# A change to a kernel

A Trainium2 kernel in raw Bass. Each change is traced through the code before it is run; then its result is given, and at the end why.

## The inputs

From the reference program:

~~~python
kernel_name = 'mk_gnn_resnorm_d1_gnn_r8_6ab0a4'
_drawn_inputs = setup_inputs
def setup_inputs(seed: int=0):
    np.random.seed(seed)
    _w = jnp.asarray
    def _rec_inputs():
        import jax
        import jax.numpy as jnp
        _gk = jax.random.key(seed)
        x = -0.0005121 + 1.001 * jax.random.normal(jax.random.fold_in(_gk, 1), (6250, 64), jnp.float32)
        src = jax.random.randint(jax.random.fold_in(_gk, 2), (200000,), 0, 6250, jnp.int32)
        dst = jax.random.randint(jax.random.fold_in(_gk, 3), (200000,), 0, 6250, jnp.int32)
        _o = jnp.argsort(dst, stable=True)
        src = src[_o]
        dst = dst[_o]
        return (x, src, dst)
    x, src, dst = _rec_inputs()
    def _L0_gnn_setup():
        import jax, jax.numpy as jnp
        import numpy as np
        N_NODES = 6250
        N_EDGES = 100000
        IN_CH = 64
        HID = 128
        OUT_CH = 64
        BN_EPS = 1e-05
        key = jax.random.key(seed)
        k = jax.random.split(key, 6)
        x = jax.random.normal(k[0], (N_NODES, IN_CH), dtype=jnp.float32)
        edge_index = jax.random.randint(k[1], (2, N_EDGES), 0, N_NODES, dtype=jnp.int64)
        gamma = jnp.ones((IN_CH,), dtype=jnp.float32)
        beta = jnp.zeros((IN_CH,), dtype=jnp.float32)
        W1 = jax.random.normal(k[2], (2 * IN_CH, HID), dtype=jnp.float32) * 0.05
        b1 = jnp.zeros((HID,), dtype=jnp.float32)
        W2 = jax.random.normal(k[3], (HID, OUT_CH), dtype=jnp.float32) * 0.05
        b2 = jnp.zeros((OUT_CH,), dtype=jnp.float32)
        return {'x': x, 'edge_index': edge_index, 'gamma': gamma, 'beta': beta, 'W1': W1, 'b1': b1, 'W2': W2, 'b2': b2}
    _L0_gnn_all = _L0_gnn_setup()
    _L0_gnn_in = {k: v for k, v in _L0_gnn_all.items() if k in ('gamma', 'beta', 'W1', 'b1', 'W2', 'b2')}
    del _L0_gnn_all
    return {'x': x, 'src': src, 'dst': dst, 'L0_gnn_gamma': _L0_gnn_in['gamma'], 'L0_gnn_beta': _L0_gnn_in['beta'], 'L0_gnn_W1': _L0_gnn_in['W1'], 'L0_gnn_b1': _L0_gnn_in['b1'], 'L0_gnn_W2': _L0_gnn_in['W2'], 'L0_gnn_b2': _L0_gnn_in['b2']}
def setup_inputs(seed=0):
    import zlib
    import numpy as np
    out = dict(_drawn_inputs(seed))
    spreads = {'L0_gnn_gamma': (1.0, 0.2),
     'L0_gnn_beta': (0.0, 0.504),
     'L0_gnn_b1': (0.0, 0.1),
     'L0_gnn_b2': (0.0, 0.1)}
    factors = {}
    for name, (base, spread) in spreads.items():
        noise = np.random.default_rng([zlib.crc32(name.encode()), seed]).standard_normal(out[name].shape)
        drawn = base * np.exp(spread * noise) if base else spread * noise
        out[name] = jnp.asarray(drawn.astype(out[name].dtype))
    for name, factor in factors.items():
        out[name] = (out[name] * factor).astype(out[name].dtype)
    return out
~~~

## The kernel

This version passes the check below. Parts that the changes do not touch are left out, as marked.

~~~python
import concourse.bass as bass
import concourse.mybir as mybir
import numpy as np
from contextlib import ExitStack
def edge_conv_program(nc, x, src, dst, gamma, beta, W1, b1, W2, b2, out):
    f32, i32, bf16 = mybir.dt.float32, mybir.dt.int32, mybir.dt.bfloat16
    ALU, ACT, AX = mybir.AluOpType, mybir.ActivationFunctionType, mybir.AxisListType
    P = 128
    N, C = x.shape
    E = src.shape[0]
    HID = W1.shape[1]
    C1 = C + 1
    TG = 4
    GE = TG * P
    WI = 2
    WE = WI * GE
    SL = 42
    NPC = 3
    SR = SL * NPC
    WB = 7
    NI = -(-E // (2 * WE)) * WI
    NW = -(-(NI // WI) // WB) * WB
    NI = NW * WI
    S = NW * WE
    BASE = (0, E - S)
    TILES = S // P
    SB = 112
# ... lines 28 to 33 stand in the diff
    REST = 8
    NX = 12
    NS = 4
    LB = NW - WB
    GROUPS = [(w, w + WB) for w in range(0, LB, WB)] + [(LB, NW - 2), (NW - 2, NW)]
    ROWS = 64 + SL
    SCALE = -(2.0 ** 112)
    EPS = 1e-5
# ... lines 42 to 48 stand in the diff
    for k in range(NI):
        if tiles == (len(picked) + 1) * TN:
            picked.append(k + 1)
        want = total * max(k - 1, 0) // (NI - REST) - tiles
        want = max(0, min(want, 8, (len(picked) + 1) * TN - tiles, total - tiles))
# ... lines 54 to 71 left out
    a_dram = nc.dram_tensor("a_dram", [N + SL, NPC, HID], bf16, kind="Internal").ap()
    xp_dram = nc.dram_tensor("xp_dram", [N + SL, C], f32, kind="Internal").ap()
    ctx = ExitStack()
    with ctx:
        def sb(name, shape, dt=f32):
            return ctx.enter_context(nc.sbuf_tensor(name, shape, dt))
        def pb(name, shape, dt=f32):
            return ctx.enter_context(nc.psum_tensor(name, shape, dt))
        def sem(name):
            return ctx.enter_context(nc.semaphore(name))
        ident = sb("ident", [P, P])
        ones = sb("ones", [P, P])
        eps_col = sb("eps_col", [P, 1])
# ... lines 85 to 88 left out
        slot_rep = sb("slot_rep", [1, SR])
        slot_key = sb("slot_key", [P, 1])
# ... lines 91 to 94 left out
        dst_r = sb("dst_r", [NW, 2, WE + 2], i32)
        win_key = sb("win_key", [NW, 2])
        win_pick = sb("win_pick", [NW, 2])
# ... lines 98 to 103 left out
        first_f = sb("first_f", [1, 2, NW + 1])
# ... lines 105 to 109 left out
        tail_far = sb("tail_far", [P, WB])
        xtab = sb("xtab", [P, NPC, TN, C], bf16)
# ... lines 112 to 120 stand in the diff
        bias1 = sb("bias1", [HID, 1])
        b2b = sb("b2b", [P, C])
        gam = sb("gam", [P, 1])
        bet = sb("bet", [P, 1])
        bn = sb("bn", [P, 6])
        oh = sb("oh", [P, NOH, 2 * GE], bf16)
        node0 = sb("node0", [P, 1])
        minus_key = sb("minus_key", [P, 1])
        xs = sb("xs", [P, NX, TG, 2, C])
        kb = sb("kb", [P, NS, 2 * WE], bf16)
        rb = sb("rb", [P, NS, WE], bf16)
        aw = sb("aw", [SR, NS, 2, HID], bf16)
        hid = sb("hid", [HID, 2, 2, GE])
# ... lines 134 to 139 left out
        best = sb("best", [P, 1 + N])
# ... lines 141 to 148 left out
        nrm = sb("nrm", [P, 5])
        yblk = sb("yblk", [P, C])
# ... lines 151 to 172 stand in the diff
        ps_acc = pb("ps_acc", [P, GE])
        ps_g = pb("ps_g", [P, GE])
        ps_r = pb("ps_r", [P, GE])
        ps_k = pb("ps_k", [P, GE])
        acc_v = ps_acc[0:ROWS, 0:WB * C1].rearrange("p (w c) -> p w c", c=C1)
# ... lines 178 to 203 stand in the diff
        order_ready, order_ps, flag_ready = sem("order_ready"), sem("order_ps"), sem("flag_ready")
# ... lines 205 to 211 stand in the diff
        key_in = [sem(f"key_in{s}") for s in range(NS)]
        rst_in = [sem(f"rst_in{s}") for s in range(NS)]
        aw_in = [sem(f"aw_in{s}") for s in range(NS)]
        xwin_in = sem("xwin_in")
        src_b_in, node_key_ready, node_ps = sem("src_b_in"), sem("node_key_ready"), sem("node_ps")
        oh_ready, segment_ps = sem("oh_ready"), sem("segment_ps")
# ... lines 218 to 223 left out
        end_step, end_sq, end_std, xwin_used = sem("end_step"), sem("end_sq"), sem("end_std"), sem("xwin_used")
        y_ready, y_out, tail_out = sem("y_ready"), sem("y_out"), sem("tail_out")
        g_in, g_pair_in, g_x_ps, g_x_sb = sem("g_in"), sem("g_pair_in"), sem("g_x_ps"), sem("g_x_sb")
        g_hid_ps, g_hid_sb, g_msg_ps, g_msg = sem("g_hid_ps"), sem("g_hid_sb"), sem("g_msg_ps"), sem("g_msg")
        g_col, g_merged, g_block, g_acc_ps, g_acc_sb = sem("g_col"), sem("g_merged"), sem("g_block"), sem("g_acc_ps"), sem("g_acc_sb")
        g_step, g_sq, g_std, g_x_in, g_y, g_out = sem("g_step"), sem("g_sq"), sem("g_std"), sem("g_x_in"), sem("g_y"), sem("g_out")
# ... lines 230 to 235 stand in the diff
            if N % P:
                body(N // P, N - P)
        def edge_tiles(eng, body):
            with eng.Fori(0, E // P) as i:
                body(i, i * P)
            if E % P:
                body(E // P, E - P)
        @block.sync
        def _(sp):
# ... lines 245 to 253 stand in the diff
            sp.dma_start(dst_r[97:NW, 0, :], overlapped(dst, 97 * WE - 1, NW - 97, WE + 2, WE)).then_inc(dst_in, 16)
            sp.dma_start(dst_r[0:96, 1, :], overlapped(dst, E - S - 1, 96, WE + 2, WE)).then_inc(dst_in, 16)
            sp.dma_start(dst_r[96:NW - 1, 1, :], overlapped(dst, E - S + 96 * WE - 1, NW - 97, WE + 2, WE)).then_inc(dst_in, 16)
            sp.dma_start(dst_r[NW - 1:NW, 1, 0:WE + 1], overlapped(dst, E - WE - 1, 1, WE + 1, WE)).then_inc(dst_in, 16)
# ... lines 258 to 260 left out
            def load_src(m):
                if m > 0:
                    sp.wait_ge(node_key_ready, m)
                for h in range(2):
                    e0 = BASE[h] + picked[m] * GE
# ... lines 266 to 271 left out
            sp.wait_ge(reset_ready, 1)
            sp.dma_start(reset_dram, reset[:, :, :].rearrange("w h e -> w (h e)")).then_inc(keys_out, 16)
# ... lines 274 to 285 stand in the diff
            sp.dma_start(xp_dram[xw:N, :], x[xw:N, :]).then_inc(xp_out, 16)
            sp.wait_ge(flag_ready, 1)
            windowed = sp.value_load(in_order[0:1, 0:1], min_val=0, max_val=1)
            def starts(ap, last):
# ... lines 290 to 309 left out
            def store_nodes(b):
                sp.wait_ge(y_ready, b + 1)
                for w in range(b * WB, (b + 1) * WB):
                    if w > 0:
                        sp.wait_ge(y_out, 32 * w)
                    firsts = starts(first_o[0:1, :, w], N - SL)
# ... lines 316 to 326 stand in the diff
                sp.wait_ge(xp_out, 48)
                load_nodes(0)
                segment = 2
                for w in range(NW):
# ... lines 331 to 340 left out
                sp.wait_ge(tail_out, 16 * WB)
# ... lines 342 to 349 stand in the diff
                    sp.wait_ge(g_y, b + 1)
                    sp.dma_start(out[bass.ds(first, P), :], yblk[:, :]).then_inc(g_out, 16)
                node_blocks(sp, node_block)
                sp.wait_ge(g_out, 16 + 16 * -(-N // P))
# ... lines 354 to 408 left out
        def _(act):
            act.wait_ge(pads_ready, 3)
            act.dma_start(first_a[:, 0, :], bass.AP(tensor=dst.tensor, offset=0, ap=[[0, 1], [WE, NW + 1], [1, 1]]),
                          allow_slow_non_contiguous=True).then_inc(win_in, 16)
            act.dma_start(first_a[:, 1, 0:NW], bass.AP(tensor=dst.tensor, offset=E - S, ap=[[0, 1], [WE, NW], [1, 1]]),
                          allow_slow_non_contiguous=True).then_inc(win_in, 16)
            for h in range(2):
# ... lines 416 to 463 stand in the diff
                    act.wait_ge(node_ps, m)
# ... lines 465 to 471 stand in the diff
            windowed = act.value_load(in_order[0:1, 0:1], min_val=0, max_val=1)
            with act.If(windowed == 1):
                def window_onehot(k):
                    w, i = divmod(k, WI)
                    s = w % NS
# ... lines 477 to 502 left out
                for k in range(NI + 2):
# ... lines 504 to 517 left out
                    if k < NI:
# ... lines 519 to 521 left out
                        for h in range(2):
# ... lines 523 to 528 stand in the diff
                        node_keys(segment)
# ... lines 530 to 557 left out
        def _(dve):
            done = [0]
            def chain(ins):
                done[0] += 1
                ins.then_inc(dve_step, 1)
                dve.wait_ge(dve_step, done[0])
# ... lines 564 to 577 left out
            dve.memset(runmax[:, 1, GE - 1:GE], SCALE).then_inc(ones_ready, 1)
            dve.memset(xwin[:, :, :], 0.0).then_inc(zeros_ready, 1)
            dve.memset(xs[:, 0, :, 1, :], 0.0).then_inc(zeros_ready, 1)
            dve.sem_inc(g_merged, 1)
            dve.wait_ge(consts_ready, 5)
# ... lines 583 to 655 stand in the diff
            chain(dve.tensor_scalar(order[:, 0:1], dst_r[0:1, 1, GE:GE + 1], -1.0, -1.0, ALU.mult, ALU.add))
            chain(dve.tensor_tensor(order[:, 2:3], order[:, 0:1], first_f[:, 0, NW:NW + 1], ALU.add))
# ... lines 658 to 667 stand in the diff
            dve.tensor_scalar(in_order[:, :], order[:, 6:7], 0.0, None, ALU.is_ge).then_inc(flag_ready, 1)
            chain(dve.memset(ps_acc[:, 0:GE - SL], 0.0))
            chain(dve.tensor_copy(slots_ps, slot_row[:, :]))
            dve.wait_ge(tail_ps, 1)
# ... lines 672 to 681 stand in the diff
                def take_nodes(m):
                    dve.wait_ge(node_key_ready, m + 1)
                    if m > 0:
                        dve.wait_ge(oh_ready, m * TN)
                    dve.tensor_copy(ps_k[0:PN, :], node_key.bitcast(f32)).then_inc(node_ps, 1)
                    dve.wait_ge(node_ps, m + 1)
                def x_rest_piece(g):
                    t0, t1 = g * TG, min(TN, g * TG + TG)
                    dve.wait_ge(x_hi, g + 1)
                    dve.tensor_tensor(xn[0:PN, t0:t1, :], xn[0:PN, t0:t1, :], xtab[0:PN, 0, t0:t1, :], ALU.subtract).then_inc(x_rest, 1)
                def x_lo_piece(g):
                    t0, t1 = g * TG, min(TN, g * TG + TG)
# ... lines 694 to 739 left out
                for k in range(NI + 2):
# ... lines 741 to 763 left out
                    if j >= 0:
                        if j + 1 < NI:
# ... lines 766 to 771 stand in the diff
                                          ALU.is_equal).then_inc(pick_ready, 1)
# ... lines 773 to 822 left out
        def _(pe):
            pe.wait_ge(consts_ready, 2)
            pe.wait_ge(src_f_ready, 1)
# ... lines 826 to 843 stand in the diff
                    for h in range(2):
# ... lines 845 to 891 stand in the diff
            windowed = pe.value_load(in_order[0:1, 0:1], min_val=0, max_val=1)
            with pe.If(windowed == 1):
                def select(n):
                    t = n % TN
                    if n < TN and t % TG == 0:
                        pe.wait_ge(x_lo, t // TG + 1)
                    pe.wait_ge(oh_ready, n + 1)
                    for w in range(NPC):
                        for h in range(2):
                            last = pe.matmul(ps_g[h * C:(h + 1) * C, :], xtab[0:PN, w, t, :], oh[0:PN, n % NOH, h * GE:(h + 1) * GE],
# ... lines 902 to 907 stand in the diff
                    for _ in range(fill[k][place] if k < NI else 0):
                        select(n)
                        n += 1
                def rows_across(k):
                    g = gathered.index(k)
                    pe.wait_ge(rows_in[g % NX], landed(g))
                    for t in range(TG):
                        last = pe.transpose(ps_x[:, t * P:(t + 1) * P], xs[:, g % NX, t, :, :].rearrange("p h c -> p (h c)"), ident[:, :])
# ... lines 916 to 918 left out
                for k in range(NI + 2):
                    select_some(k, 0)
                    j = k - 1
                    if 0 <= j < NI:
# ... lines 923 to 925 left out
                        for h in range(2):
                            last = pe.matmul(ps_m[h * C:(h + 1) * C, :], w2[:, :], hid[:, j % 2, h, :], start=True, stop=True)
                        last.then_inc(msg_ps, 1)
                    select_some(k, 1)
# ... lines 930 to 935 stand in the diff
                    if k < NI:
# ... lines 937 to 939 left out
                    if k < NI:
# ... lines 941 to 947 left out
                        for h in range(2):
                            last = pe.matmul(ps_h[:, h, :], w_xs[h * C:(h + 1) * C, :], xg[h * C:(h + 1) * C, k % 2, :],
# ... lines 950 to 955 left out
                    if j >= 0:
# ... lines 957 to 963 left out
                        for t in range(TG):
                            for h in range(2):
                                last = pe.matmul(ps_acc[h * 64:h * 64 + SL, p * C1:(p + 1) * C1], pick[:, j % 2, t * 2 + h, :],
                                                 rows[:, j % 2, t * 2 + h, :], start=(i == 0 and t == 0),
                                                 stop=(i == WI - 1 and t == TG - 1))
# ... lines 969 to 974 stand in the diff
                    pe.wait_ge(consts_ready, 4)
                    pe.wait_ge(g_pair_in, gathered)
                    for side in range(2):
                        last = pe.transpose(ps_x[0:C, side * P:(side + 1) * P], pair[:, side, :], ident[:, :])
# ... lines 979 to 985 stand in the diff
                def node_block(b, first):
                    pe.wait_ge(g_acc_sb, b + 1)
                    pe.wait_ge(g_block, b + 1)
                    pe.transpose(ps_acc[:, 0:C1], msg[:, :], ident[0:C1, 0:C1]).then_inc(g_acc_ps, 1)
# ... lines 990 to 1004 left out
~~~

## The check

Each version is built for the chip and then run in the instruction-level simulator with its race detector on. The run must end, and the outputs must be finite and agree with the reference within bounds. A version can fail by a data race, a semaphore race, a deadlock, NaN or inf, wrong values, a read of memory that it has not written, or a refusal by the build. The simulator fills memory that was never written with NaN and refuses most reads of bytes that still belong to an earlier tile.

## Change 1, to the kernel above

~~~diff
--- before.py
+++ after.py
@@ -28,6 +28,9 @@
     NB = TILES // SB
     PN, TN = 125, N // 125
     XG = -(-TN // TG)
+    TH = TN // 2
+    AG = -(-TH // TG)
+    AU = 2 * AG
     NOH = 14
     AHEAD = 5
     PICKED = 26
@@ -42,7 +45,7 @@
     FAR = 1.0e6
     GT = -(-E // P)
     ND = 8
-    assert C == 64 and HID == P and S <= E < 2 * S and TILES == NB * SB and N == PN * TN and NW <= P
+    assert C == 64 and HID == P and S <= E < 2 * S and TILES == NB * SB and N == PN * TN and TN == 2 * TH and NW <= P
     assert E - S >= 1 and 2 * S - E >= GE and SB % TG == 0
     total = PICKED * TN
     picked, fill, tiles, taken_at = [], [], 0, []
@@ -112,9 +115,9 @@
         late = sb("late", [P, TN * C])
         part = sb("part", [P, C])
         part_sq = sb("part_sq", [P, C])
-        w_a = sb("w_a", [C, HID])
+        w_a = sb("w_a", [P, HID])
         w_b = sb("w_b", [P, HID])
-        w_ab = sb("w_ab", [C, HID])
+        w_ab = sb("w_ab", [P, HID])
         w_xs = sb("w_xs", [P, HID])
         w2 = sb("w2", [HID, C])
         b1c = sb("b1c", [HID, 1])
@@ -151,22 +154,25 @@
         src_tv = src_t[:, :].rearrange("p (h b e) -> p h b e", h=2, b=NB)
         src_b = src_t[0:PN, 0:2 * GE]
         xn = late[:, :].rearrange("p (t c) -> p t c", c=C)
+        xn_v = late[:, :].rearrange("p (q a) -> p q a", q=TH)
         xf = late[0:C, 0:2 * P]
         node_key = best[0:PN, 0:GE].bitcast(bf16)
         xg = best[:, GE:3 * GE].rearrange("p (u e) -> p u e", u=2)
         onehot = best[0:SR, 3 * GE:5 * GE].bitcast(bf16).rearrange("p (u h e) -> p u h e", u=2, h=2)
         pick = best[:, 5 * GE:5 * GE + 2 * TG * 2 * SL].rearrange("p (u n s) -> p u n s", u=2, s=SL)
-        a_st = oh[:, :, :].rearrange("p n e -> p (n e)")[:, 0:NS * TG * NPC * HID]\
-            .rearrange("p (s t w c) -> p s t w c", s=NS, t=TG, w=NPC)
+        a_st = oh[:, :, :].rearrange("p n e -> p (n e)")[:, 0:4 * TG * NPC * HID]\
+            .rearrange("p (s t h w c) -> p s t h w c", s=2, t=TG, h=2, w=NPC)
         keys, reset = oh[0:NW, NOH - 4:NOH - 2, :], oh[0:NW, NOH - 2:NOH, :]
         step = step_t[0:NW, :, :]
         sums = step_t[:, :, :].rearrange("p h e -> p (h e)")[0:ROWS, 0:WB * C].rearrange("p (w c) -> p w c", c=C)
         res, cen = part[:, :], part_sq[:, :]
-        xt = best[0:C, 0:N]
-        xc = kb[:, :, :].rearrange("p s e -> p (s e)").bitcast(f32)[0:PN, 0:TN * C].rearrange("p (t c) -> p t c", c=C)
+        xt = best[:, 0:TH * PN]
+        fold = best[:, TH * PN:TH * PN + P]
+        stat = best[:, TH * PN + P:TH * PN + P + 16]
+        squares = kb[:, :, :].rearrange("p s e -> p (s e)").bitcast(f32)[:, 0:TH * PN]
         src_f = rb[:, :, :].rearrange("p s e -> p (s e)").bitcast(f32)[0:SB, 0:2 * NB * P]\
             .rearrange("p (h b e) -> p h b e", h=2, b=NB)
-        last_r = hid[0:NW, :, :, :].rearrange("p a h e -> p a (h e)")
+        last_r = best[0:NW, 8 * GE:8 * GE + 2 * WE].rearrange("p (h e) -> p h e", h=2)
         ps_x = pb("ps_x", [P, GE])
         ps_h = pb("ps_h", [HID, 2, GE])
         ps_m = pb("ps_m", [P, GE])
@@ -178,26 +184,29 @@
         slots_ps = ps_acc[:, GE - SL:GE]
         slots_v = slots_ps.rearrange("p (a n) -> p a n", a=1).to_broadcast([P, TG * 2, SL])
         ps_xt = [ps_x, ps_k]
-        ps_a = [ps_x, ps_m, ps_k]
+        ps_a = [ps_x, ps_m, ps_k, ps_r]
         ps_order = ps_acc[0:1, 0:1]
         node_keys_ps = ps_k[0:PN, :].bitcast(bf16)
-        ps_sum = ps_g[:, 0:C]
-        ps_var = ps_g[:, 0:2]
-        ps_bias = ps_g[:, 0:1]
+        ps_sum = ps_g[:, 0:1]
+        ps_var = ps_g[:, 1:2]
+        ps_bias = ps_g[:, 2:3]
         ps_slot = ps_m[0:SR, 0:1]
         ps_tail = ps_m[0:ROWS, 0:WB + 1]
         ps_src = [ps_h[:, 0, :], ps_h[:, 1, :]]
+        X_PARTS = [(0, 3 * TG), (3 * TG, TH)]
         SRC_GROUPS = [(1, 3), (3, 5), (5, NB)]
         LAST_GROUPS = [(i, h) for i in range(WI) for h in range(2)]
         consts_ready, ones_ready, zeros_ready = sem("consts_ready"), sem("ones_ready"), sem("zeros_ready")
         cols_ready = sem("cols_ready")
         x_hi, x_rest, x_mid, x_lo = sem("x_hi"), sem("x_rest"), sem("x_mid"), sem("x_lo")
-        src_first, src_in, dst_in, x_in = sem("src_first"), sem("src_in"), sem("dst_in"), sem("x_in")
+        src_first, src_in, dst_in = sem("src_first"), sem("src_in"), sem("dst_in")
+        x_in = [sem(f"x_in{n}") for n in range(2)]
+        fold_sum_ready, warm = sem("fold_sum_ready"), sem("warm")
         win_in, par_in = sem("win_in"), sem("par_in")
         pads_ready = sem("pads_ready")
         src_f_ready, src_ps, src_ix_ready = sem("src_f_ready"), sem("src_ps"), sem("src_ix_ready")
         xt_ps, xt_sb = sem("xt_ps"), sem("xt_sb")
-        part_ready, sum_ps, xc_ready, sq_ready, var_ps = sem("part_ready"), sem("sum_ps"), sem("xc_ready"), sem("sq_ready"), sem("var_ps")
+        part_ready, sum_ps, mean_ready, sq_ready, var_ps = sem("part_ready"), sem("sum_ps"), sem("mean_ready"), sem("sq_ready"), sem("var_ps")
         std_in, std_ready, fold_ready, bias_ps, weights_ready = sem("std_in"), sem("std_ready"), sem("fold_ready"), sem("bias_ps"), sem("weights_ready")
         keys_ready, reset_ready, step_ready = sem("keys_ready"), sem("reset_ready"), sem("step_ready")
         last_r_ready, last_ps, last_ready = sem("last_r_ready"), sem("last_ps"), sem("last_ready")
@@ -205,7 +214,7 @@
         slot_ps, slot_key_ready = sem("slot_ps"), sem("slot_key_ready")
         firsts_ready, tail_ps, tail_ready = sem("firsts_ready"), sem("tail_ps"), sem("tail_ready")
         a_ps, a_hi, a_rest, a_mid, a_lo = sem("a_ps"), sem("a_hi"), sem("a_rest"), sem("a_mid"), sem("a_lo")
-        a_out = [sem(f"a_out{s}") for s in range(NS)]
+        a_out = [sem(f"a_out{s}") for s in range(2)]
         keys_out, xp_out = sem("keys_out"), sem("xp_out")
         dve_step = sem("dve_step")
         rows_in = [sem(f"rows_in{u}") for u in range(NX)]
@@ -230,6 +239,8 @@
         block = ctx.enter_context(nc.Block())
         def overlapped(ap, start, rows_, width, stride):
             return bass.AP(tensor=ap.tensor, offset=start, ap=[[stride, rows_], [1, width]])
+        def unit_tiles(u):
+            return min(TG, TH - u // 2 * TG)
         def node_blocks(eng, body):
             with eng.Fori(0, N // P) as b:
                 body(b, b * P)
@@ -245,9 +256,10 @@
             for h in range(2):
                 tiles = src[BASE[h]:BASE[h] + S].rearrange("(b q e) -> q b e", q=SB, e=P)
                 sp.dma_start(src_tv[0:SB, h, 0, :], tiles[:, 0, :]).then_inc(src_first, 16)
-            nodes = x.rearrange("(p t) c -> p t c", t=TN)
-            sp.dma_start(xn[0:112, :, :], nodes[0:112, :, :]).then_inc(x_in, 16)
-            sp.dma_start(xn[112:PN, :, :], nodes[112:PN, :, :]).then_inc(x_in, 16)
+            nodes = x.rearrange("(p q h) c -> p q (h c)", h=2, q=TH)
+            for n, (q0, q1) in enumerate(X_PARTS):
+                for p0, p1 in ((0, 112), (112, PN)):
+                    sp.dma_start(xn_v[p0:p1, q0:q1, :], nodes[p0:p1, q0:q1, :]).then_inc(x_in[n], 16)
             sp.wait_ge(pads_ready, 2)
             sp.dma_start(dst_r[0:1, 0, 1:WE + 2], overlapped(dst, 0, 1, WE + 1, WE)).then_inc(dst_in, 16)
             sp.dma_start(dst_r[1:97, 0, :], overlapped(dst, WE - 1, 96, WE + 2, WE)).then_inc(dst_in, 16)
@@ -274,12 +286,13 @@
             sp.wait_ge(zeros_ready, 2)
             sp.dma_start(a_dram[N:N + SL, :, :].rearrange("n w c -> n (w c)"), zeros[0:SL, :]).then_inc(keys_out, 16)
             sp.dma_start(xp_dram[N:N + SL, :], zeros_f[0:SL, :]).then_inc(xp_out, 16)
-            table = a_dram[0:N, :, :].rearrange("(p t) w c -> p t w c", t=TN)
-            for g in range(XG):
-                t0, t1 = g * TG, min(TN, g * TG + TG)
-                sp.wait_ge(a_lo, g + 1)
+            table = a_dram[0:N, :, :].rearrange("(p q h) w c -> p q (h w c)", h=2, q=TH)
+            for g in range(AG):
+                q0, q1 = g * TG, min(TH, g * TG + TG)
+                sp.wait_ge(a_lo, 2 * g + 2)
                 for p0, p1 in ((0, 112), (112, PN)):
-                    sp.dma_start(table[p0:p1, t0:t1, :, :], a_st[p0:p1, g % NS, 0:t1 - t0, :, :]).then_inc(a_out[g % NS], 16)
+                    sp.dma_start(table[p0:p1, q0:q1, :], a_st[p0:p1, g % 2, 0:q1 - q0, :, :, :].rearrange("p t h w c -> p t (h w c)"))\
+                        .then_inc(a_out[g % 2], 16)
             xw = 96 * (N // 96)
             sp.dma_start(xp_dram[0:xw, :].rearrange("(p t) c -> p (t c)", p=96),
                          x[0:xw, :].rearrange("(p t) c -> p (t c)", p=96)).then_inc(xp_out, 16)
@@ -316,11 +329,11 @@
                     for h in range(2):
                         sp.dma_start(out[bass.ds(firsts[h], SL), :], y[h * 64:h * 64 + SL, w % WB, :]).then_inc(y_out, 16)
             with sp.If(windowed == 1):
-                sp.wait_ge(weights_ready, 1)
+                sp.wait_ge(weights_ready, 2)
                 sp.wait_ge(src_ix_ready, 5)
                 sp.wait_ge(keys_out, 48)
-                for s in range(NS):
-                    sp.wait_ge(a_out[s], 32 * len(range(s, XG, NS)))
+                for s in range(2):
+                    sp.wait_ge(a_out[s], 32 * len(range(s, AG, 2)))
                 for w in range(NS):
                     load_window(w)
                 load_src(1)
@@ -342,8 +355,8 @@
             with sp.Else():
                 sp.wait_ge(keys_out, 48)
                 sp.wait_ge(xp_out, 48)
-                for s in range(NS):
-                    sp.wait_ge(a_out[s], 32 * len(range(s, XG, NS)))
+                for s in range(2):
+                    sp.wait_ge(a_out[s], 32 * len(range(s, AG, 2)))
                 def node_block(b, first):
                     sp.wait_ge(g_step, b * 6 + 2)
                     sp.dma_start(xblk[:, :], x[bass.ds(first, P), :]).then_inc(g_x_in, 16)
@@ -416,48 +429,55 @@
                 act.dma_start(w_b[h * C:(h + 1) * C, :], W1[C:2 * C, :]).then_inc(par_in, 16)
                 act.dma_start(gam[h * C:(h + 1) * C, :], gamma.rearrange("(c a) -> c a", a=1)).then_inc(par_in, 16)
                 act.dma_start(bet[h * C:(h + 1) * C, :], beta.rearrange("(c a) -> c a", a=1)).then_inc(par_in, 16)
-            act.dma_start(w_a[:, :], W1[0:C, :]).then_inc(par_in, 16)
+                act.dma_start(w_a[h * C:(h + 1) * C, :], W1[0:C, :]).then_inc(par_in, 16)
             act.dma_start(w2[:, :], W2).then_inc(par_in, 16)
             act.dma_start(b1c[:, :], b1.rearrange("(c a) -> c a", a=1)).then_inc(par_in, 16)
             act.dma_start(b2b[:, :], b2.rearrange("(a c) -> a c", a=1).to_broadcast([P, C])).then_inc(par_in, 16)
             act.sem_inc(g_out, 16)
             act.sem_inc(g_acc_sb, 1)
             act.sem_inc(g_step, 6)
-            for g in range(XG):
-                t0, t1 = g * TG, min(TN, g * TG + TG)
+            act.wait_ge(ones_ready, 3)
+            act.activation(bn[:, 2:3], eps_col[:, :], ACT.Sqrt).then_inc(warm, 1)
+            for g in range(AG):
+                q0, q1 = g * TG, min(TH, g * TG + TG)
                 act.wait_ge(xt_ps, g + 1)
-                act.activation(xt[:, t0 * PN:t1 * PN], ps_xt[g % 2][0:C, 0:(t1 - t0) * PN], ACT.Copy).then_inc(xt_sb, 1)
-            act.wait_ge(xc_ready, 1)
-            act.activation(xc, xc, ACT.Square).then_inc(sq_ready, 1)
-            for g in range(XG):
+                act.activation(xt[:, q0 * PN:q1 * PN], ps_xt[g % 2][:, 0:(q1 - q0) * PN], ACT.Copy, accum_out=stat[:, g:g + 1])\
+                    .then_inc(xt_sb, 1)
+            act.wait_ge(mean_ready, 1)
+            act.activation(squares, xt, ACT.Square, bias=stat[:, AG + 1:AG + 2], accum_out=stat[:, AG + 2:AG + 3]).then_inc(sq_ready, 1)
+            def x_hi_piece(g):
                 t0, t1 = g * TG, min(TN, g * TG + TG)
                 act.activation(xtab[0:PN, 0, t0:t1, :], xn[0:PN, t0:t1, :], ACT.Copy).then_inc(x_hi, 1)
+            for g in range(4):
+                x_hi_piece(g)
+            act.wait_ge(warm, 1)
             act.wait_ge(std_in, 1)
             act.activation(bn[:, 2:3], bn[:, 1:2], ACT.Sqrt).then_inc(std_ready, 1)
-            def split_hi(g):
-                t0, t1 = g * TG, min(TN, g * TG + TG)
-                act.wait_ge(a_ps, g + 1)
-                if g >= NS:
-                    act.wait_ge(a_out[g % NS], 32 * (g // NS))
-                act.activation(a_st[0:PN, g % NS, 0:t1 - t0, 0, :],
-                               ps_a[g % 3][0:PN, 0:(t1 - t0) * HID].rearrange("p (t c) -> p t c", c=HID), ACT.Copy).then_inc(a_hi, 1)
-            def split_mid(g):
-                t0, t1 = g * TG, min(TN, g * TG + TG)
-                act.wait_ge(a_rest, g + 1)
-                act.activation(a_st[0:PN, g % NS, 0:t1 - t0, 1, :],
-                               ps_a[g % 3][0:PN, 0:(t1 - t0) * HID].rearrange("p (t c) -> p t c", c=HID), ACT.Copy).then_inc(a_mid, 1)
-            split_hi(0)
-            for g in range(XG):
-                if g + 1 < XG:
-                    split_hi(g + 1)
-                split_mid(g)
+            def split_hi(u):
+                n = unit_tiles(u)
+                act.wait_ge(a_ps, u // 2 + 1)
+                if u >= 4 and u % 2 == 0:
+                    act.wait_ge(a_out[u // 2 % 2], 32 * (u // 4))
+                act.activation(a_st[0:PN, u // 2 % 2, 0:n, u % 2, 0, :],
+                               ps_a[u % 4][0:PN, 0:n * HID].rearrange("p (t c) -> p t c", c=HID), ACT.Copy).then_inc(a_hi, 1)
+            def split_mid(u):
+                n = unit_tiles(u)
+                act.wait_ge(a_rest, u + 1)
+                act.activation(a_st[0:PN, u // 2 % 2, 0:n, u % 2, 1, :],
+                               ps_a[u % 4][0:PN, 0:n * HID].rearrange("p (t c) -> p t c", c=HID), ACT.Copy).then_inc(a_mid, 1)
             act.wait_ge(step_ready, 1)
             act.activation(down[:, :, :], step[:, :, :], ACT.Relu, scale=-1.0, accum_out=order_col[:, :]).then_inc(order_ready, 1)
+            split_hi(0)
+            for u in range(AU):
+                if u + 1 < AU:
+                    split_hi(u + 1)
+                split_mid(u)
+            for g in range(4, XG):
+                x_hi_piece(g)
             last_v = last_key[:, :, :, :].rearrange("p (w i) t h -> p t w i h", i=WI)
-            for n, (i, h) in enumerate(LAST_GROUPS):
+            def last_piece(n, i, h):
                 act.wait_ge(last_ps, n + 1)
-                act.activation(last_v[:, :, :, i, h], ps_src[n % 2][:, 0:TG * NW].rearrange("p (t w) -> p t w", w=NW),
-                               ACT.Copy).then_inc(last_ready, 1)
+                act.activation(last_v[:, :, :, i, h], ps_r[:, 0:TG * NW].rearrange("p (t w) -> p t w", w=NW), ACT.Copy).then_inc(last_ready, 1)
             def node_keys(m):
                 act.wait_ge(src_b_in, 32 * m + 32)
                 if m > 0:
@@ -465,7 +485,7 @@
                 act.activation(node_key, src_b, ACT.Identity, bias=node0[0:PN, :]).then_inc(node_key_ready, 1)
             act.wait_ge(cols_ready, 1)
             node_keys(0)
-            act.wait_ge(weights_ready, 1)
+            act.wait_ge(weights_ready, 2)
             act.wait_ge(ones_ready, 3)
             act.wait_ge(cols_ready, 2)
             act.wait_ge(flag_ready, 1)
@@ -523,6 +543,8 @@
                             act.activation(hid[:, k % 2, h, :], ps_h[:, h, :], ACT.Relu, bias=bias1[:, :]).then_inc(hid_sb, 1)
                     if k + 1 < NI:
                         window_onehot(k + 1)
+                    for n in range(2 * k, min(2 * k + 2, len(LAST_GROUPS))):
+                        last_piece(n, *LAST_GROUPS[n])
                     for g in range(2 * k, min(2 * k + 2, XG)):
                         x_mid_piece(g)
                     if segment < PICKED and k == first_step[segment - 1] + 1:
@@ -583,73 +605,72 @@
             dve.tensor_scalar(node0[:, :], part_col[:, :], -float(TN), 0.5, ALU.mult, ALU.add).then_inc(cols_ready, 1)
             chain(dve.tensor_scalar(upper[:, :], part_col[:, :], 64.0, -64.0, ALU.is_ge, ALU.mult))
             chain(dve.tensor_tensor(slot0[:, :], part_col[:, :], upper[:, :], ALU.add))
-            dve.wait_ge(x_in, 32)
-            dve.tensor_reduce(part[0:PN, :], xn[0:PN, :, :].rearrange("p t c -> p c t"), AX.X, ALU.add).then_inc(part_ready, 1)
-            dve.wait_ge(src_in, 32)
-            dve.tensor_copy(src_f[:, :, 1:NB, :], src_tv[0:SB, :, 1:NB, :]).then_inc(src_f_ready, 1)
+            for h in range(2):
+                dve.tensor_tensor(fold[:, h * C:(h + 1) * C], ident[:, 0:C], ident[:, C:P], ALU.add).then_inc(fold_sum_ready, 1)
+            dve.wait_ge(xt_sb, AG)
+            dve.tensor_reduce(stat[:, AG:AG + 1], stat[:, 0:AG], AX.X, ALU.add).then_inc(part_ready, 1)
             dve.wait_ge(sum_ps, 1)
-            dve.scalar_tensor_tensor(xc, ps_sum[0:PN, :].rearrange("p (a c) -> p a c", a=1).to_broadcast([PN, TN, C]), -1.0 / N,
-                                     xn[0:PN, :, :], ALU.mult, ALU.add).then_inc(xc_ready, 1)
+            dve.tensor_scalar(stat[:, AG + 1:AG + 2], ps_sum, -1.0 / N, None, ALU.mult).then_inc(mean_ready, 1)
+            dve.wait_ge(mean_ready, 1)
+            chain(dve.tensor_scalar(bn[:, 0:1], stat[:, AG + 1:AG + 2], -1.0, None, ALU.mult))
+            dve.wait_ge(slot_ps, 1)
+            dve.tensor_copy(slot_key[0:SR, :], ps_slot).then_inc(slot_key_ready, 1)
+            dve.wait_ge(slot_key_ready, 1)
+            dve.tensor_scalar(minus_key[0:SR, :], slot_key[0:SR, :], -1.0, None, ALU.mult).then_inc(cols_ready, 1)
+            dve.wait_ge(par_in, 176)
+            chain(dve.tensor_tensor(w_ab[:, :], w_a[:, :], w_b[:, :], ALU.subtract))
             dve.wait_ge(dst_in, 96)
             chain(dve.tensor_scalar(win_key[:, :], dst_r[:, :, 1:2].rearrange("w h a -> w (h a)"), -1.0, None, ALU.add))
             chain(dve.memset(win_key[0:1, 0:1], -1.0))
             for h in range(2):
                 dve.tensor_scalar(keys[:, h, :], dst_r[:, h, 1:WE + 1], win_key[:, h:h + 1], None, ALU.subtract).then_inc(keys_ready, 1)
             dve.tensor_tensor(step[:, :, :], dst_r[:, :, 1:WE + 2], dst_r[:, :, 0:WE + 1], ALU.subtract).then_inc(step_ready, 1)
-            dve.wait_ge(sq_ready, 1)
-            dve.tensor_reduce(part_sq[0:PN, :], xc.rearrange("p t c -> p c t"), AX.X, ALU.add).then_inc(part_ready, 1)
-            dve.wait_ge(step_ready, 1)
-            dve.tensor_scalar(reset[:, :, :], step[:, :, 0:WE], SCALE, None, ALU.mult).then_inc(reset_ready, 1)
+            dve.wait_ge(var_ps, 1)
+            dve.tensor_scalar(bn[:, 1:2], ps_var, 1.0 / N, EPS, ALU.mult, ALU.add).then_inc(std_in, 1)
+            dve.wait_ge(std_ready, 1)
+            chain(dve.reciprocal(bn[:, 3:4], bn[:, 2:3]))
+            chain(dve.tensor_tensor(bn[:, 4:5], bn[:, 3:4], gam[:, :], ALU.mult))
+            dve.tensor_scalar(w_ab[:, :], w_ab[:, :], bn[:, 4:5], None, ALU.mult).then_inc(fold_ready, 1)
+            chain(dve.tensor_tensor(bn[:, 3:4], bn[:, 0:1], bn[:, 4:5], ALU.mult))
+            dve.tensor_tensor(bn[:, 5:6], bet[:, :], bn[:, 3:4], ALU.subtract).then_inc(fold_ready, 1)
+            dve.tensor_scalar(w_xs[:, :], w_b[:, :], bn[:, 4:5], None, ALU.mult).then_inc(weights_ready, 1)
+            def split_rest(u):
+                n = unit_tiles(u)
+                bank = ps_a[u % 4][0:PN, 0:n * HID].rearrange("p (t c) -> p t c", c=HID)
+                dve.wait_ge(a_hi, u + 1)
+                dve.tensor_tensor(bank, bank, a_st[0:PN, u // 2 % 2, 0:n, u % 2, 0, :], ALU.subtract).then_inc(a_rest, 1)
+            def split_lo(u):
+                n = unit_tiles(u)
+                bank = ps_a[u % 4][0:PN, 0:n * HID].rearrange("p (t c) -> p t c", c=HID)
+                dve.wait_ge(a_mid, u + 1)
+                dve.tensor_tensor(a_st[0:PN, u // 2 % 2, 0:n, u % 2, 2, :], bank, a_st[0:PN, u // 2 % 2, 0:n, u % 2, 1, :],
+                                  ALU.subtract).then_inc(a_lo, 1)
             def take_src(n):
                 b0, b1 = SRC_GROUPS[n]
                 dve.wait_ge(src_ps, n + 2)
                 dve.tensor_copy(src_ix[:, b0:b1, :, :],
                                 ps_src[(n + 1) % 2][:, 0:(b1 - b0) * 2 * SB].rearrange("p (b h q) -> p b q h", h=2, q=SB))\
                     .then_inc(src_ix_ready, 1)
-            take_src(0)
-            take_src(1)
-            dve.wait_ge(var_ps, 1)
-            dve.tensor_scalar(bn[:, 1:2], ps_var[:, 0:1], 1.0 / N, EPS, ALU.mult, ALU.add).then_inc(std_in, 1)
-            chain(dve.tensor_scalar(bn[:, 0:1], ps_var[:, 1:2], 1.0 / N, None, ALU.mult))
-            dve.wait_ge(std_ready, 1)
-            dve.wait_ge(par_in, 160)
-            chain(dve.reciprocal(bn[:, 3:4], bn[:, 2:3]))
-            chain(dve.tensor_tensor(bn[:, 4:5], bn[:, 3:4], gam[:, :], ALU.mult))
-            chain(dve.tensor_tensor(bn[:, 3:4], bn[:, 0:1], bn[:, 4:5], ALU.mult))
-            chain(dve.tensor_tensor(bn[:, 5:6], bet[:, :], bn[:, 3:4], ALU.subtract))
-            chain(dve.tensor_tensor(w_ab[:, :], w_a[:, :], w_b[0:C, :], ALU.subtract))
-            chain(dve.tensor_scalar(w_ab[:, :], w_ab[:, :], bn[0:C, 4:5], None, ALU.mult))
-            dve.tensor_scalar(w_xs[:, :], w_b[:, :], bn[:, 4:5], None, ALU.mult).then_inc(fold_ready, 1)
-            def split_rest(g):
-                n = (min(TN, g * TG + TG) - g * TG) * HID
-                bank = ps_a[g % 3][0:PN, 0:n].rearrange("p (t c) -> p t c", c=HID)
-                dve.wait_ge(a_hi, g + 1)
-                dve.tensor_tensor(bank, bank, a_st[0:PN, g % NS, 0:n // HID, 0, :], ALU.subtract).then_inc(a_rest, 1)
-            def split_lo(g):
-                n = (min(TN, g * TG + TG) - g * TG) * HID
-                bank = ps_a[g % 3][0:PN, 0:n].rearrange("p (t c) -> p t c", c=HID)
-                dve.wait_ge(a_mid, g + 1)
-                dve.tensor_tensor(a_st[0:PN, g % NS, 0:n // HID, 2, :], bank, a_st[0:PN, g % NS, 0:n // HID, 1, :],
-                                  ALU.subtract).then_inc(a_lo, 1)
-            dve.wait_ge(xt_ps, XG)
+            dve.wait_ge(step_ready, 1)
+            dve.tensor_scalar(reset[:, :, :], step[:, :, 0:WE], SCALE, None, ALU.mult).then_inc(reset_ready, 1)
             split_rest(0)
-            for g in range(XG):
-                if g + 1 < XG:
-                    split_rest(g + 1)
-                split_lo(g)
-            take_src(2)
+            for u in range(AU):
+                if u + 1 < AU:
+                    split_rest(u + 1)
+                if u == 0:
+                    dve.wait_ge(src_in, 32)
+                    dve.tensor_copy(src_f[:, :, 1:NB, :], src_tv[0:SB, :, 1:NB, :]).then_inc(src_f_ready, 1)
+                split_lo(u)
+                if u in (3, 5, 7):
+                    take_src((u - 3) // 2)
             dve.wait_ge(bias_ps, 1)
             dve.tensor_tensor(bias1[:, :], ps_bias, b1c[:, :], ALU.add).then_inc(weights_ready, 1)
             dve.wait_ge(win_in, 32)
             chain(dve.memset(first_a[:, 0, 0:1], 0))
             chain(dve.tensor_copy(first_f[:, :, :], first_a[:, :, :]))
+            dve.sem_inc(firsts_ready, 1)
             chain(dve.tensor_copy(first_o[:, :, :], first_a[:, :, :]))
             chain(dve.tensor_copy(first_o[:, 1, 0:1], first_a[:, 0, NW:NW + 1]))
-            chain(dve.tensor_copy(win_pick[:, :], win_key[:, :]))
-            chain(dve.tensor_scalar(win_pick[0:1, 1:2], first_f[:, 0, NW:NW + 1], -1.0, None, ALU.add))
-            for h in range(2):
-                chain(dve.tensor_scalar(last_r[:, h, :], dst_r[:, h, 1:WE + 1], win_pick[:, h:h + 1], None, ALU.subtract))
-                dve.scalar_tensor_tensor(last_r[:, h, :], step[:, h, 1:WE + 1], 0.0, last_r[:, h, :], ALU.is_gt, ALU.mult).then_inc(last_r_ready, 1)
             chain(dve.tensor_tensor(span[:, :, :], first_f[:, :, 1:NW + 1], first_f[:, :, 0:NW], ALU.subtract))
             chain(dve.tensor_reduce(order[:, 0:1], span[:, :, :].rearrange("a h w -> a (h w)"), AX.X, ALU.max))
             chain(dve.tensor_scalar(order[:, 1:2], order[:, 0:1], -1.0, float(SL - 1), ALU.mult, ALU.add))
@@ -658,10 +679,6 @@
             chain(dve.tensor_scalar(order[:, 0:1], first_f[:, 0, LB - 1:LB], -1.0, -float(SL), ALU.mult, ALU.add))
             chain(dve.tensor_tensor(order[:, 3:4], order[:, 0:1], first_f[:, 0, NW:NW + 1], ALU.add))
             chain(dve.tensor_scalar(order[:, 4:5], first_f[:, 1, LB - 1:LB], -1.0, float(N - SL), ALU.mult, ALU.add))
-            dve.wait_ge(slot_ps, 1)
-            dve.tensor_copy(slot_key[0:SR, :], ps_slot).then_inc(slot_key_ready, 1)
-            dve.wait_ge(slot_key_ready, 1)
-            dve.tensor_scalar(minus_key[0:SR, :], slot_key[0:SR, :], -1.0, None, ALU.mult).then_inc(cols_ready, 1)
             dve.wait_ge(order_ps, 1)
             chain(dve.tensor_scalar(order[:, 5:6], ps_order, -1.0, None, ALU.mult))
             chain(dve.tensor_reduce(order[:, 6:7], order[:, 1:6], AX.X, ALU.min))
@@ -672,10 +689,15 @@
             chain(dve.tensor_scalar(tail_f[0:ROWS, :], ps_tail[:, 0:WB], slot0[0:ROWS, :], None, ALU.add))
             chain(dve.tensor_tensor(tail_far[0:ROWS, :], tail_f[0:ROWS, :], ps_tail[:, 1:WB + 1], ALU.is_ge))
             dve.scalar_tensor_tensor(tail_ix[0:ROWS, :], tail_far[0:ROWS, :], FAR, tail_f[0:ROWS, :], ALU.mult, ALU.add).then_inc(tail_ready, 1)
-            dve.wait_ge(last_ready, len(LAST_GROUPS))
+            chain(dve.tensor_copy(win_pick[:, :], win_key[:, :]))
+            chain(dve.tensor_scalar(win_pick[0:1, 1:2], first_f[:, 0, NW:NW + 1], -1.0, None, ALU.add))
+            dve.wait_ge(a_ps, AG)
+            for h in range(2):
+                chain(dve.tensor_scalar(last_r[:, h, :], dst_r[:, h, 1:WE + 1], win_pick[:, h:h + 1], None, ALU.subtract))
+                dve.scalar_tensor_tensor(last_r[:, h, :], step[:, h, 1:WE + 1], 0.0, last_r[:, h, :], ALU.is_gt, ALU.mult).then_inc(last_r_ready, 1)
             dve.wait_ge(keys_out, 48)
-            for s in range(NS):
-                dve.wait_ge(a_out[s], 32 * len(range(s, XG, NS)))
+            for s in range(2):
+                dve.wait_ge(a_out[s], 32 * len(range(s, AG, 2)))
             dve.wait_ge(flag_ready, 1)
             windowed = dve.value_load(in_order[0:1, 0:1], min_val=0, max_val=1)
             with dve.If(windowed == 1):
@@ -766,6 +788,8 @@
                             dve.wait_ge(msg_ps, j + 2)
                         else:
                             dve.wait_ge(turn_ps, j + 1)
+                        if j == 0:
+                            dve.wait_ge(last_ready, len(LAST_GROUPS))
                         dve.tensor_tensor(pick[:, j % 2, :, :], slots_v,
                                           last_key[:, j, :, :].rearrange("p t h -> p (t h)")
                                           .rearrange("p (n a) -> p n a", a=1).to_broadcast([P, TG * 2, SL]),
@@ -826,18 +850,23 @@
             for h in range(2):
                 last = pe.transpose(ps_src[0][:, h * SB:(h + 1) * SB], src_f[:, h, 0, :], ident[0:SB, 0:SB])
             last.then_inc(src_ps, 1)
-            pe.wait_ge(x_in, 32)
-            for g in range(XG):
-                t0, t1 = g * TG, min(TN, g * TG + TG)
+            for g in range(AG):
+                q0, q1 = g * TG, min(TH, g * TG + TG)
+                for n in range(2):
+                    if q0 == X_PARTS[n][0]:
+                        pe.wait_ge(x_in[n], 32)
                 if g >= 2:
                     pe.wait_ge(xt_sb, g - 1)
-                for t in range(t0, t1):
-                    last = pe.transpose(ps_xt[g % 2][0:C, (t - t0) * PN:(t - t0 + 1) * PN], xn[0:PN, t, :], ident[0:PN, 0:PN])
+                for q in range(q0, q1):
+                    last = pe.transpose(ps_xt[g % 2][:, (q - q0) * PN:(q - q0 + 1) * PN], xn_v[0:PN, q, :], ident[0:PN, 0:PN])
                 last.then_inc(xt_ps, 1)
-                if g == 3:
-                    pe.wait_ge(ones_ready, 1)
-                    pe.wait_ge(part_ready, 1)
-                    pe.matmul(ps_sum, ones[0:PN, :], part[0:PN, :], start=True, stop=True).then_inc(sum_ps, 1)
+            pe.wait_ge(fold_sum_ready, 2)
+            pe.wait_ge(part_ready, 1)
+            pe.matmul(ps_sum, fold, stat[:, AG:AG + 1], start=True, stop=True).then_inc(sum_ps, 1)
+            pe.wait_ge(consts_ready, 4)
+            pe.matmul(ps_slot, slot_rep[:, :], ones[0:1, 0:1], start=True, stop=True).then_inc(slot_ps, 1)
+            pe.wait_ge(sq_ready, 1)
+            pe.matmul(ps_var, fold, stat[:, AG + 2:AG + 3], start=True, stop=True).then_inc(var_ps, 1)
             def transpose_src(n):
                 b0, b1 = SRC_GROUPS[n]
                 for b in range(b0, b1):
@@ -845,47 +874,39 @@
                         c0 = ((b - b0) * 2 + h) * SB
                         last = pe.transpose(ps_src[(n + 1) % 2][:, c0:c0 + SB], src_f[:, h, b, :], ident[0:SB, 0:SB])
                 last.then_inc(src_ps, 1)
-            pe.wait_ge(src_f_ready, 2)
-            transpose_src(0)
-            pe.wait_ge(src_ix_ready, 2)
-            transpose_src(1)
-            pe.wait_ge(part_ready, 2)
-            for col, of in ((0, part_sq), (1, part)):
-                for h in range(2):
-                    last = pe.matmul(ps_var[h * C:(h + 1) * C, col:col + 1], of[0:PN, :], ones[0:PN, 0:1], start=True, stop=True)
-            last.then_inc(var_ps, 1)
-            pe.wait_ge(src_ix_ready, 3)
-            transpose_src(2)
+            def table_tiles(g):
+                q0, q1 = g * TG, min(TH, g * TG + TG)
+                if g >= 2:
+                    pe.wait_ge(a_lo, 2 * g - 2)
+                for q in range(q0, q1):
+                    for h in range(2):
+                        last = pe.matmul(ps_a[(2 * g + h) % 4][0:PN, (q - q0) * HID:(q - q0 + 1) * HID],
+                                         xt[h * C:(h + 1) * C, q * PN:(q + 1) * PN], w_ab[h * C:(h + 1) * C, :], start=True, stop=True)
+                last.then_inc(a_ps, 1)
+            pe.wait_ge(slot_key_ready, 1)
             pe.wait_ge(fold_ready, 1)
-            pe.matmul(ps_bias, w_a[:, :], bn[0:C, 5:6], start=True, stop=True).then_inc(bias_ps, 1)
-            pe.wait_ge(xt_sb, XG)
-            for g in range(XG):
-                t0, t1 = g * TG, min(TN, g * TG + TG)
-                if g >= 3:
-                    pe.wait_ge(a_lo, g - 2)
-                for t in range(t0, t1):
-                    last = pe.matmul(ps_a[g % 3][0:PN, (t - t0) * HID:(t - t0 + 1) * HID], xt[:, t * PN:(t + 1) * PN], w_ab[:, :],
-                                     start=True, stop=True)
-                last.then_inc(a_ps, 1)
-            pe.wait_ge(a_lo, XG)
-            pe.wait_ge(consts_ready, 4)
-            pe.matmul(ps_slot, slot_rep[:, :], ones[0:1, 0:1], start=True, stop=True).then_inc(slot_ps, 1)
-            pe.wait_ge(src_ix_ready, 5)
-            for n, (i, h) in enumerate(LAST_GROUPS):
-                pe.wait_ge(last_r_ready, h + 1)
-                if n >= 2:
-                    pe.wait_ge(last_ready, n - 1)
-                for t in range(TG):
-                    e0 = (i * TG + t) * P
-                    last = pe.transpose(ps_src[n % 2][:, t * NW:(t + 1) * NW], last_r[:, h, e0:e0 + P], ident[0:NW, 0:NW])
-                last.then_inc(last_ps, 1)
+            table_tiles(0)
+            pe.wait_ge(fold_ready, 2)
+            pe.matmul(ps_bias, w_a[0:C, :], bn[0:C, 5:6], start=True, stop=True).then_inc(bias_ps, 1)
+            for g in range(AG):
+                if g + 1 < AG:
+                    table_tiles(g + 1)
+                if g == 0:
+                    pe.wait_ge(src_f_ready, 2)
+                    transpose_src(0)
+                if g == 1:
+                    pe.wait_ge(src_ix_ready, 2)
+                    transpose_src(1)
+                if g == 4:
+                    pe.wait_ge(src_ix_ready, 3)
+                    transpose_src(2)
             pe.wait_ge(order_ready, 1)
             pe.matmul(ps_order, order_col[:, :], ones[0:NW, 0:1], start=True, stop=True).then_inc(order_ps, 1)
-            pe.wait_ge(slot_key_ready, 1)
+            pe.wait_ge(firsts_ready, 1)
+            pe.wait_ge(a_lo, AU)
             pe.matmul(ps_tail[0:64, :], ones[0:1, 0:64], first_f[:, 0, LB:NW + 1], start=True, stop=True)
             pe.matmul(ps_tail[64:ROWS, :], ones[0:1, 0:SL], first_f[:, 1, LB:NW + 1], start=True, stop=True).then_inc(tail_ps, 1)
-            pe.wait_ge(weights_ready, 1)
-            pe.wait_ge(last_ready, len(LAST_GROUPS))
+            pe.wait_ge(weights_ready, 2)
             pe.wait_ge(tail_ready, 1)
             pe.wait_ge(ones_ready, 4)
             pe.wait_ge(flag_ready, 1)
@@ -902,6 +923,14 @@
                                              start=(t == 0 and w == 0), stop=(t == TN - 1 and w == NPC - 1))
                     if t == TN - 1:
                         last.then_inc(segment_ps, 1)
+                def last_piece(m, i, h):
+                    pe.wait_ge(last_r_ready, h + 1)
+                    if m >= 1:
+                        pe.wait_ge(last_ready, m)
+                    for t in range(TG):
+                        e0 = (i * TG + t) * P
+                        last = pe.transpose(ps_r[:, t * NW:(t + 1) * NW], last_r[:, h, e0:e0 + P], ident[0:NW, 0:NW])
+                    last.then_inc(last_ps, 1)
                 n = 0
                 def select_some(k, place):
                     nonlocal n
@@ -930,6 +959,8 @@
                     j = k - 2
                     if j >= 0:
                         pe.wait_ge(run_ready, j + 1)
+                        if j == 0:
+                            pe.wait_ge(last_ready, len(LAST_GROUPS))
                         for t in range(TG):
                             last = pe.transpose(ps_r[:, t * P:(t + 1) * P], runmax[:, j % 2, t * P:(t + 1) * P], ident[:, :])
                         last.then_inc(turn_ps, 1)
@@ -969,6 +1000,8 @@
                         if j == GROUPS[group][1] * WI - 1:
                             last.then_inc(acc_ps, 1)
                     select_some(k, 3)
+                    for m in range(2 * k, min(2 * k + 2, len(LAST_GROUPS))):
+                        last_piece(m, *LAST_GROUPS[m])
             with pe.Else():
                 def edge_tile(i, first):
                     gathered = pe.to_reg(i * 32 + 32)
@@ -979,7 +1012,7 @@
                     last.then_inc(g_x_ps, 1)
                     pe.wait_ge(g_x_sb, i + 1)
                     pe.matmul(ps_h[:, 0, 0:P], w_xs[0:C, :], xf[:, 0:P], start=True, stop=False)
-                    pe.matmul(ps_h[:, 0, 0:P], w_ab[:, :], xf[:, P:2 * P], start=False, stop=True).then_inc(g_hid_ps, 1)
+                    pe.matmul(ps_h[:, 0, 0:P], w_ab[0:C, :], xf[:, P:2 * P], start=False, stop=True).then_inc(g_hid_ps, 1)
                     pe.wait_ge(g_hid_sb, i + 1)
                     pe.matmul(ps_m[0:C, 0:P], w2[:, :], hid[:, 0, 0, 0:P], start=True, stop=True).then_inc(g_msg_ps, 1)
                 edge_tiles(pe, edge_tile)
~~~

### Trace

1. The hunks, in order.
- Constants TH=25, AG=7, AU=14 and a new assert. `w_a`, `w_ab` grow to 128 partitions.
- Views: `xn_v`; `a_st` with two slots; `xt`, `fold`, `stat`, `last_r` inside `best`; `squares` inside `kb`.
- PSUM: `ps_a` gains `ps_r`; `ps_sum`, `ps_var`, `ps_bias` become columns 0, 1, 2 of `ps_g`.
- Semaphores: `x_in` becomes two, `a_out` two; `fold_sum_ready`, `warm`, `mean_ready` are new.
- SP: x loads, table stores, `weights_ready` 2. ACT: transposed copies with accumulators, Square, reordered splits, late `last_piece`.
- DVE: statistics by `fold`, earlier weights, source copies inside the split loop, later `last_r`.
- PE: paired transposes, `table_tiles`, last-key transposes moved into the main loop through `ps_r`.

2. Sizes. N=6250, PN=125, TN=50, NI=196, NW=98. In `best` (6251 columns), `xt` is 0:3125, `fold` 3125:3253, `stat` 3253:3269, `last_r` 4096:6144; none overlap. `squares` needs 3125 of the 4096 fp32 in `kb`. `a_st` takes 4·4·3·128 = 6144 of 14336 elements of `oh`; keys start at 10240. All fit.

3. Loads and transposes. Row p·50+2q+h lands in `xn_v[p, q, h*64+c]`, the same bytes as `xn[p, 2q+h, c]`. `X_PARTS` is (0,12),(12,25); PE waits `x_in[0]` at g=0 and `x_in[1]` at g=3 (q0=12), 32 each from two DMAs. Group 2 reads q 8 to 11, inside the first part. Each [125,128] tile gives [128,125]; four take 500 columns of a bank. Reuse waits `xt_sb >= g-1`, so group 2 waits for the copy of group 0. ACT reads `xn` after `xt_ps` 7, which follows both x waits.

4. Statistics. Copies fill stat columns 0 to 6; DVE reduces after `xt_sb` 7. `fold[p, j]` is 1 where p and j agree modulo 64, so the product sums both halves for each channel. Column 8 is minus the mean, the Square bias; column 9 holds the squares. `1.0 / N` and EPS give the variance, and bn column 0 is the mean again. Can PE write `ps_var` while DVE reads `ps_sum` in the same bank? `sq_ready` follows `mean_ready`, which is that read's completion. `ps_bias` follows `fold_ready`, after the `ps_var` read.

5. Removed `pe.wait_ge(ones_ready, 1)`: is `ones` written before the `ps_slot` matmul? The write of `ones` is not printed. If it is a DVE memset ahead of the printed `ones_ready` increment, it stands before both fold writes and the `part_ready` reduce on DVE, and PE waits for both of these, plus `consts_ready` 4. The Trainium skill's SBUF/PSUM notes call the VectorE queue strict FIFO. It remains a point to carry to the end. `eps_col` has the same sort of hidden write, covered by `act.wait_ge(ones_ready, 3)`.

6. Weights. Parameter DMAs: four per half plus three, 11·16 = 176, as waited. `w_ab` is subtracted under `chain`, scaled, then `fold_ready` 1; bn column 5 gives 2, awaited before `ps_bias`. `weights_ready` counts `w_xs` and `bias1`; SP, ACT and PE now wait 2. ACT's warm write to bn column 2 is awaited through `warm` before the real Sqrt.

7. Table matmuls. `table_tiles(g)` puts h=0 in bank 2g mod 4 and h=1 in the next. The halves run on row groups 0 and 64; the Trainium skill's PSUM page forbids different row tiles in one bank at a time. Even banks (`ps_x`, `ps_k`) see only h=0, odd ones (`ps_m`, `ps_r`) only h=1. Reuse at g=2 waits `a_lo` 2, at g=6 `a_lo` 10, so the units two groups back are finished. `ps_slot` in `ps_m` is read before `slot_key_ready`, awaited before group 0.

8. Slots. At u=4 ACT waits `a_out[0] >= 32`, at u=6 `a_out[1] >= 32`, at u=12 `a_out[0] >= 96`. A slot's next stores cannot be in flight before that wait, so each threshold counts whole earlier pairs. Final values are 128 and 96, matching `len(range(s, AG, 2))`. The last group has one tile: `unit_tiles(12)` = 1.

9. Does the split loop deadlock? At ACT u=3, `split_hi(4)` needs `a_out[0]` 32, hence `a_lo` 2 from units 0 and 1, whose `split_mid` is already issued. SP needs `reset_ready`, which DVE gives before `split_rest(0)`. DVE copies `src_f` at u=0 after `split_rest(1)`, needing only `a_ps` 1; PE waits for it after `table_tiles(1)`. `take_src(1)` at u=5 follows `split_rest(6)`, which needs group 3; PE transposes source group 1 before that group. `take_src(2)` at u=7 comes after `split_lo(7)`, making `a_lo` 8, what `table_tiles(5)` wants before `transpose_src(2)`. No cycle appears. `load_src(0)`'s wait is left out.

10. Tail and order. `ps_tail` writes `ps_m` after `a_lo` 14 and `firsts_ready` 1, the latter raised after the chained `first_f` copy. No other printed line increments `firsts_ready`. DVE clears `ps_acc` only after it has read `ps_order`.

11. `last_r` and `ps_r`. Can the loop overwrite `last_r` before PE reads it? `xg`, `onehot`, `pick` end at column 3232, below 4096. PE does pieces 0,1 at the end of k=0 and 2,3 at the end of k=1; ACT copies them in the same iterations. Piece 1 waits `last_ready` 1, given by ACT after hidden values and one-hots that depend on earlier PE work. PE's first run transpose into `ps_r`, at k=2, waits `last_ready` 4; DVE's pick for j=0 waits 4 too. Table use of `ps_r` ended by `a_lo` 14.

12. Aliases on entry to the loop. `node_key` (columns 0:512) overwrites `xt` from ACT, after `split_hi(12)` waited `a_ps` 7. `pick` overlaps `fold`, whose readers finished before `var_ps`. Window loads into `kb` and `rb` wait `weights_ready` 2 and `src_ix_ready` 5, after Square and the source transposes. One-hots reach `oh` after DVE waits all `a_out`. `xtab` piece order is kept, and `x_rest_piece` waits `x_hi`.

13. Weighing. No certain fault was found. The riskiest new access is the run transpose into `ps_r` against the last-key copies, closed by `pe.wait_ge(last_ready, len(LAST_GROUPS))` at j=0. The residual doubts are the dropped `ones_ready` wait, an ordering race if the FIFO order were not counted, and unprinted waits in SP and gpsimd. The forecast is a pass.

Verdict before the run: it passes the check (chance of passing: 80 in 100).

### Result

The version passed the check.

## Why change 1 passed

A near version read memory that it had not written, or went out of bounds:

~~~text
RuntimeError: Attempt to read data for sbuf tensor first_f (id: 28) accessed memory that's uninitialized
~~~

From that version to this one:

~~~diff
--- before.py
+++ after.py
@@ -669,4 +669,5 @@
             chain(dve.memset(first_a[:, 0, 0:1], 0))
             chain(dve.tensor_copy(first_f[:, :, :], first_a[:, :, :]))
+            dve.sem_inc(firsts_ready, 1)
             chain(dve.tensor_copy(first_o[:, :, :], first_a[:, :, :]))
             chain(dve.tensor_copy(first_o[:, 1, 0:1], first_a[:, 0, NW:NW + 1]))
@@ -902,5 +903,6 @@
             pe.wait_ge(order_ready, 1)
             pe.matmul(ps_order, order_col[:, :], ones[0:NW, 0:1], start=True, stop=True).then_inc(order_ps, 1)
-            pe.wait_ge(slot_key_ready, 1)
+            pe.wait_ge(firsts_ready, 1)
+            pe.wait_ge(a_lo, AU)
             pe.matmul(ps_tail[0:64, :], ones[0:1, 0:64], first_f[:, 0, LB:NW + 1], start=True, stop=True)
             pe.matmul(ps_tail[64:ROWS, :], ones[0:1, 0:SL], first_f[:, 1, LB:NW + 1], start=True, stop=True).then_inc(tail_ps, 1)
~~~

The change moves the `slot_key` copy early: `dve.wait_ge(slot_ps, 1)` and `slot_key_ready` now stand before the window keys, whereas `first_f` is still written late, after the split loop and `dve.wait_ge(win_in, 32)`. In the kernel before the change that copy stood on DVE after the chained `first_f` copy, so PE's `pe.wait_ge(slot_key_ready, 1)` before the `ps_tail` matmuls also covered `first_f`. Moved, it no longer does.

The near version kept that old wait, and its message names `first_f` as uninitialized. The likely reader is the `ps_tail` matmul on `first_f[:, 0, LB:NW + 1]`, since the differing lines guard exactly that read. The passing version adds `dve.sem_inc(firsts_ready, 1)` after `chain(dve.tensor_copy(first_f[:, :, :], first_a[:, :, :]))`. `chain` waits for `dve_step`, so the increment follows the copy's completion, and PE waits `firsts_ready` 1.

`pe.wait_ge(a_lo, AU)` is a second guard: `ps_tail` lies in `ps_m`, as unit 13 does, and PE had waited only `a_lo` 10. Its absence alone is not run. The deciding rule, that a wait covers only what precedes its increment, comes from the code; the message confirms it.

On a chip. No chip run of this version is shown, and a pass in the simulator leaves that open.

The trace in hindsight. Step 10 decided it: `firsts_ready` 1 follows the chained copy, and `a_lo` 14 frees `ps_m`. It did not note that the old `slot_key_ready` wait had covered `first_f`; step 13 ranked the `ps_r` accesses as riskiest instead.
Step 9 is false in "needing only `a_ps` 1": `split_rest(1)` waits `a_hi` 2, and the `src_f` copy also waits `src_in` 32. No cycle follows from either.
Step 5 rests on the unprinted write of `ones`, and step 9 leaves open the `load_src` wait; the pass settles both for the checker, as it does the unprinted SP and gpsimd waits of step 13. The other counts recompute.

To carry over. When a change moves the instruction that raises a semaphore earlier on its engine, list every buffer whose readers relied on that wait through program order, and check that each has a wait on an increment that follows its own write's completion.
